# A change to a kernel

A Trainium2 kernel in raw Bass. Each change is traced through the code before it is run; then its result is given, and at the end why.

## The inputs

The reference program's inputs, by name, type and shape:

~~~text
x: float32 [3125, 256]
src: int32 [50000]
dst: int32 [50000]
L0_gnn_W_in: float32 [256, 256]
L0_gnn_b_in: float32 [256]
L0_gnn_W_out: float32 [256, 256]
L0_gnn_b_out: float32 [256]
L1_gnn_W0: float32 [256, 256]
L1_gnn_att_src0: float32 [1, 8, 32]
L1_gnn_att_dst0: float32 [1, 8, 32]
L1_gnn_b0: float32 [256]
L1_gnn_W1: float32 [64, 256]
L1_gnn_att_src1: float32 [1, 1, 64]
L1_gnn_att_dst1: float32 [1, 1, 64]
L1_gnn_b1: float32 [64]
L2_gnn_W: float32 [256, 256]
L2_gnn_att_src: float32 [4, 64]
L2_gnn_att_dst: float32 [4, 64]
L2_gnn_bias: float32 [256]
L3_gnn_weight: float32 [256, 256]
L3_gnn_attn_l: float32 [4, 64]
L3_gnn_attn_r: float32 [4, 64]
~~~

## The kernel

This version passes the check below. Parts that the changes do not touch are left out, as marked.

~~~python
import concourse.bass as bass
from concourse import mybir
from contextlib import ExitStack
F32 = mybir.dt.float32
I32 = mybir.dt.int32
ALU = mybir.AluOpType
ACT = mybir.ActivationFunctionType
AX = mybir.AxisListType
DVE_ENGINE = mybir.EngineType.DVE
PE_ENGINE = mybir.EngineType.PE
N, D, E = 3125, 256, 50000
P = 128
NT = -(-N // P)
NPAD = NT * P
NLAST = N - (NT - 1) * P
ET = -(-E // P)
STEPS = ET + NT - 1
HALF = 4
PAIRS = -(-STEPS // (2 * HALF))
GROUPS = 2 * PAIRS
TABLE = (GROUPS + 1) * HALF
TG = -(-ET // P)
PADF = 4096.0
RUN = -(-E // P)
RUNPAD = -(-RUN // 8) * 8
RLAST = E - (P - 1) * RUN
MAXH = 8
SW = D + 2 * MAXH
KSTEPS = 6
BIG = 3.0e38
EPS_LN = 1e-5
CH = 5
def gnn_kernel(nc, x_in, src_in, dst_in, win, b_in, wout, b_out, w0, as0, ad0, b0,
               w2, as2, ad2, b2, w3, al3, ar3, out):
    ctx = ExitStack()
    with ctx:
        def sb(name, shape, dt=F32):
            return ctx.enter_context(nc.sbuf_tensor(name, shape, dt))
        def pb(name, shape, dt=F32):
            return ctx.enter_context(nc.psum_tensor(name, shape, dt))
        phase_sems = []
        def sem(name):
            s = nc.alloc_semaphore(name=name)
            phase_sems.append(s)
            return s
        def end_phase():
            nc.clear_and_free_semaphores(phase_sems)
            nc.all_engine_barrier()
            phase_sems.clear()
        def dram(name, shape, dt=F32):
            return nc.dram_tensor(name, shape, dt, kind="Internal").ap()
# ... lines 52 to 60 left out
        def rows(t):
            return t.rearrange("(b p) d -> p b d", p=P)
        x = sb("x", [P, NT, D])
        feat = sb("feat", [P, NT * SW])
        acc = sb("acc", [P, NT * SW])
# ... lines 66 to 71 left out
        wraw = sb("wraw", [P, 3, 2, D])
        bias = sb("bias", [P, 4, D])
        att = sb("att", [P, 6, D])
        msg = sb("msg", [P, 2 * HALF, SW])
        onehot = sb("onehot", [P, 2, HALF, P])
        onehot_t = sb("onehot_t", [P, 2, HALF, P])
        z = sb("z", [P, 2, HALF, MAXH])
        node_ad = sb("node_ad", [P, NT * 2 * MAXH])
        node_ad3 = node_ad[:, :].rearrange("p (b w) -> p b w", w=2 * MAXH)
        wself = sb("wself", [P, NT, MAXH])
        mx = sb("mx", [P, NT, MAXH])
        idx_ring = sb("idx_ring", [P, 2 * HALF], I32)
        small_ring = sb("small_ring", [P, 2, HALF * MAXH])
        step_src = sb("step_src", [P, TABLE], I32)
        step_dst = sb("step_dst", [P, TABLE])
        step_tile = sb("step_tile", [1, TABLE], I32)
        run_src = sb("run_src", [P, RUNPAD], I32)
# ... lines 89 to 102 left out
        psum_a = pb("psum_a", [P, 4, 512])
        psum_t = pb("psum_t", [P, 2, 512])
        psum_e = pb("psum_e", [P, 2, 512])
# ... lines 106 to 109 left out
        SPAD = NT - 1 + TG * P + P
# ... lines 111 to 130 left out
        consts_set = sem("consts_set")
# ... lines 132 to 140 left out
        with nc.Block() as block:
            @block.sync
            def _(sp):
                sp.wait_ge(pads_set, 5)
                for k, a in enumerate((src_in, dst_in)):
                    full = (TG - 1) * P
                    sp.dma_start(raw_i[:, k, 0:TG - 1, :],
                                 a[0:full * P].rearrange("(g p e) -> p g e", p=P, e=P)).then_inc(rows_loaded, 16)
                    r = E // P - full
                    sp.dma_start(raw_i[0:r, k, TG - 1, :],
                                 a[full * P:(full + r) * P].rearrange("(p e) -> p e", e=P)).then_inc(rows_loaded, 16)
                    sp.dma_start(raw_i[r:r + 1, k, TG - 1, 0:E % P],
                                 a[E - E % P:E].rearrange("(p e) -> p e", p=1)).then_inc(rows_loaded, 16)
                whole = (P - 1) * RUN
                for dest, a, shift in ((run_src, src_in, 0), (cur_i, dst_in, 0)):
                    sp.dma_start(dest[0:P - 1, 0:RUN],
                                 a[0:whole].rearrange("(p e) -> p e", e=RUN)).then_inc(runs_loaded, 16)
                    sp.dma_start(dest[P - 1:P, 0:RLAST],
                                 a[whole:E].rearrange("(p e) -> p e", p=1)).then_inc(runs_loaded, 16)
                sp.dma_start(prev_i[0:1, 1:RUN], dst_in[0:RUN - 1].rearrange("(p e) -> p e", p=1)).then_inc(runs_loaded, 16)
                sp.dma_start(prev_i[1:P - 1, :], dst_in[RUN - 1:whole - 1].rearrange("(p e) -> p e", e=RUN)).then_inc(runs_loaded, 16)
                sp.dma_start(prev_i[P - 1:P, 0:RLAST], dst_in[whole - 1:E - 1].rearrange("(p e) -> p e", p=1)).then_inc(runs_loaded, 16)
            @block.scalar
            def _(act):
                act.dma_start(wraw[:, 0, :, :], win.rearrange("(k p) n -> p k n", p=P)).then_inc(w_loaded, 16)
                act.dma_start(wraw[:, 1, :, :], wout.rearrange("(k p) n -> p k n", p=P)).then_inc(w_loaded, 16)
                act.dma_start(wraw[:, 2, :, :], w0.rearrange("(k p) n -> p k n", p=P)).then_inc(w_loaded, 16)
                act.wait_ge(pads_set, 5)
                act.dma_start(x[:, 0:NT - 1, :], x_in[0:(NT - 1) * P, :].rearrange("(b p) d -> p b d", p=P)).then_inc(x_loaded, 16)
                act.dma_start(x[0:NLAST, NT - 1, :], x_in[(NT - 1) * P:N, :]).then_inc(x_loaded, 16)
                act.dma_start(weights[:, 3, :, :], w2.rearrange("(k p) n -> p k n", p=P)).then_inc(v_loaded, 16)
                act.dma_start(weights[:, 4, :, :], w3.rearrange("(k p) n -> p k n", p=P)).then_inc(v_loaded, 16)
                for k, a in enumerate((b_in, b_out, b0, b2)):
                    act.dma_start(bias[:, k, :], a.rearrange("(a n) -> a n", a=1).to_broadcast([P, D])).then_inc(v_loaded, 16)
                for k, a in enumerate((as0, ad0, as2, ad2, al3, ar3)):
                    act.dma_start(att[:, k, :], a.rearrange("(a n) -> a n", a=1).to_broadcast([P, D])).then_inc(v_loaded, 16)
                act.wait_ge(x_loaded, 32)
                act.wait_ge(v_loaded, 192)
                for w in range(3):
                    act.wait_ge(w_turned, w + 1)
                    nc.scalar.copy(weights[:, w, :, :], psum_a[:, w, :].rearrange("p (k n) -> p k n", k=2)).then_inc(w_copied, 1)
            @block.gpsimd
            def _(pool):
                nc.gpsimd.memset(raw_i[:, 0, :, :], 0).then_inc(pads_set, 1)
                nc.gpsimd.memset(raw_i[:, 1, :, :], int(PADF)).then_inc(pads_set, 1)
                nc.gpsimd.memset(x[:, NT - 1, :], 0.0).then_inc(pads_set, 1)
                nc.gpsimd.memset(run_src[:, :], 0).then_inc(pads_set, 1)
                nc.gpsimd.memset(tmp_i[:, 2560:3072 + RUN], -1).then_inc(pads_set, 1)
                nc.gpsimd.memset(ident[:, :], 0.0).then_inc(pool_step, 1)
                nc.gpsimd.memset(lower[:, :], 1.0).then_inc(pool_step, 1)
                nc.gpsimd.memset(ones[:, :], 1.0).then_inc(pool_step, 1)
                nc.gpsimd.memset(acc[:, 2048:2048 + 2 * SPAD], 0.0).then_inc(pool_step, 1)
                nc.gpsimd.iota(iota_i, pattern=[[1, 512]], base=0, channel_multiplier=0).then_inc(pool_step, 1)
                pool.wait_ge(pool_step, 5)
                nc.gpsimd.affine_select(out=ident[:, :], in_=ident[:, :], compare_op=ALU.not_equal, fill=1.0,
                                        base=0, pattern=[[-1, P]], channel_multiplier=1).then_inc(consts_set, 1)
                nc.gpsimd.affine_select(out=lower[:, :], in_=lower[:, :], compare_op=ALU.is_ge, fill=0.0,
                                        base=0, pattern=[[1, P]], channel_multiplier=-1).then_inc(consts_set, 1)
                for s in range(2 * HALF):
                    nc.gpsimd.memset(msg[:, s, D:D + 1], 1.0).then_inc(consts_set, 1)
            @block.tensor
            def _(pe):
                pe.wait_ge(consts_set, 10)
                pe.wait_ge(w_loaded, 48)
                for w in range(3):
                    for k in range(2):
                        for j in range(2):
                            last = nc.tensor.transpose(psum_a[:, w, k * D + j * P:k * D + (j + 1) * P],
                                                       wraw[:, w, j, k * P:(k + 1) * P], ident[:, :])
                    last.then_inc(w_turned, 1)
                pe.wait_ge(rows_float, 1)
                for k in range(2):
                    for g in range(TG):
                        last = nc.tensor.transpose(psum_t[:, k, g * P:(g + 1) * P], raw_f[:, k, g, :], ident[:, :])
                    last.then_inc(rows_turned, 1)
                pe.wait_ge(counted, 1)
                nc.tensor.matmul(psum_e[:, 0, 0:NT - 1], ones[:, :], cnt, start=True, stop=True).then_inc(cnt_summed, 1)
            @block.vector
            def _(dve):
                done = [0]
                def link(ins):
                    done[0] += 1
                    ins.then_inc(setup_chain, 1)
                    dve.wait_ge(setup_chain, done[0])
                V = nc.vector
# ... lines 226 to 266 left out
        def project(name, source, w):
# ... lines 268 to 279 left out
            with nc.Block() as block:
                @block.scalar
                def _(act):
                    with act.Fori(0, NT // CH) as c:
                        nc.scalar.copy(stage, src_flat[:, bass.ds(c * (CH * D), CH * D)]).then_inc(staged, 1)
                        act.wait_ge(turned, c + 1)
                        nc.scalar.copy(xt[:, 0:4 * D], turn).then_inc(copied, 1)
                        nc.scalar.copy(xt[:, 4 * D:5 * D], turn_e).then_inc(copied, 1)
                        act.wait_ge(product, c + 1)
                        act.sem_inc(gate, 1)
                        for t in range(CH):
                            nc.scalar.copy(feat[:, bass.ds(c * (CH * SW) + t * SW, D)],
                                           prod[:, t * D:(t + 1) * D]).then_inc(stored, 1)
                @block.tensor
                def _(pe):
                    with pe.Fori(0, NT // CH) as c:
                        pe.wait_ge(staged, c + 1)
                        for t in range(CH):
                            for k in range(2):
                                at = (2 * t + k) * P
                                o = turn[:, at:at + P] if t < 4 else turn_e[:, at - 8 * P:at - 7 * P]
                                last = nc.tensor.transpose(o, stage[:, at:at + P], ident[:, :])
                        last.then_inc(turned, 1)
                        pe.wait_ge(copied, c * 2 + 2)
                        for t in range(CH):
                            for k in range(2):
                                last = nc.tensor.matmul(prod[:, t * D:(t + 1) * D], xt[:, (2 * t + k) * P:(2 * t + k + 1) * P],
                                                        weights[:, w, k, :], start=(k == 0), stop=(k == 1))
                        last.then_inc(product, 1)
                        pe.wait_ge(stored, c * CH + CH)
        def edge_pass(name, table, heads, passes):
            width = D + heads if heads else D
            W = D + heads if heads else D + 1
            fetched = [sem(f"{name}_fetched{s}") for s in range(2 * HALF)]
            idx_copied = sem(name + "_e_idx_copied")
            gate = sem(name + "_e_gate")
            oh_ready = sem(name + "_e_oh_ready")
# ... lines 317 to 329 left out
            NSTEP = GROUPS * HALF
            why = "the tables are built with tiles in this range"
            def tile_of(engine, g, k):
                return nc.values_load(step_tile[0:1, bass.ds(g * HALF + k, 1)], engines=(engine,),
                                      min_val=0, max_val=NT - 1, skip_runtime_bounds_check_because=why)
            def loop_passes(eng, body):
                if passes == 1:
                    body(0)
                else:
                    with eng.Fori(0, passes) as r:
                        body(r)
            with nc.Block() as block:
                if not heads:
                    @block.sync
                    def _(sp):
                        def one(r):
                            sp.wait_ge(term_ready, r + 1)
                            sp.dma_start(rows(table), feat3[:, :, 0:D]).then_inc(table_ready, 16)
                        loop_passes(sp, one)
                        sp.wait_ge(table_ready, 16 * passes)
                @block.gpsimd
                def _(pool):
                    def one(r):
                        def group(i, a, first):
                            g = 2 * i + a
                            if not first:
                                pool.wait_ge(agg_done, r * NSTEP + (g - 1) * HALF)
                                pool.sem_inc(gate, 1)
                            nc.gpsimd.tensor_copy(idx_ring[:, a * HALF:(a + 1) * HALF],
                                                  step_src[:, bass.ds(g * HALF, HALF)]).then_inc(idx_copied, 1)
                            pool.wait_ge(idx_copied, r * GROUPS + g + 1)
                            pool.sem_inc(gate, 1)
                            for k in range(HALF):
                                s = a * HALF + k
                                pool.indirect_dma_start(
                                    out=msg[:, s, 0:width], out_offset=None, in_=table[:, :],
                                    in_offset=bass.IndirectOffsetOnAxis(ap=idx_ring[:, s:s + 1], axis=0)
                                ).then_inc(fetched[s], 16)
                        for a in range(2):
                            group(0, a, True)
                        with pool.Fori(1, PAIRS) as i:
                            for a in range(2):
                                group(i, a, False)
                        if passes > 1:
                            pool.wait_ge(table_ready, r * 16 + 16)
                    loop_passes(pool, one)
                @block.tensor
                def _(pe):
                    def one(r):
                        def turn(g, b):
                            pe.wait_ge(oh_ready, r * (GROUPS + 1) + g + 1)
                            for k in range(HALF):
                                last = nc.tensor.transpose(psum_t[:, b, k * P:(k + 1) * P], onehot[:, b, k, :], ident[:, :])
                            last.then_inc(t_done, 1)
                        def expand(g, b):
                            pe.wait_ge(oht_ready, g + 1)
                            for k in range(HALF):
                                tile = tile_of(PE_ENGINE, g, k)
                                last = nc.tensor.matmul(psum_e[:, b, k * 16:(k + 1) * 16], onehot_t[:, b, k, :],
                                                        node_ad[:, bass.ds(tile * 16, 16)], start=True, stop=True)
                            last.then_inc(ex_done, 1)
                        def group(i, a, first):
                            g = 2 * i + a
                            if heads:
                                if not (first and a == 0):
                                    pe.wait_ge(oht_ready, g)
                                turn(g + 1, 1 - a)
                                pe.wait_ge(wm_ready, g + 1)
                            else:
                                pe.wait_ge(oh_ready, r * (GROUPS + 1) + g + 1)
                            for k in range(HALF):
                                s = a * HALF + k
                                if not heads:
                                    pe.wait_ge(fetched[s], (r * PAIRS + i + 1) * 16)
                                if not (first and a == 0):
                                    pe.wait_ge(acc_done, r * NSTEP + (g - 1) * HALF + k + 1)
                                nc.tensor.matmul(psum_a[:, k, 0:W], onehot[:, a, k, :], msg[:, s, 0:W],
                                                 start=True, stop=True).then_inc(agg_done, 1)
                            if heads:
                                if not (first and a == 0):
                                    pe.wait_ge(z_ready, g)
                                expand(g + 1, 1 - a)
                        if heads:
                            turn(0, 0)
                            expand(0, 0)
                        elif passes > 1:
                            pe.wait_ge(acc_clear, r + 1)
                        for a in range(2):
                            group(0, a, True)
                        with pe.Fori(1, PAIRS) as i:
                            for a in range(2):
                                group(i, a, False)
                    loop_passes(pe, one)
                if heads:
                    @block.scalar
                    def _(act):
                        def copy_turned(g, b):
                            act.wait_ge(t_done, g + 1)
                            nc.scalar.copy(onehot_t[:, b, :, :].rearrange("p k e -> p (k e)"),
                                           psum_t[:, b, :]).then_inc(oht_ready, 1)
                        def group(i, a, first):
                            g = 2 * i + a
                            act.wait_ge(z_ready, g + 1)
                            nc.scalar.activation(msg[:, a * HALF:(a + 1) * HALF, D:D + heads], z[:, a, :, 0:heads],
                                                 ACT.Exp).then_inc(w_ready, 1)
                            if not (first and a == 0):
                                act.wait_ge(ex_done, g)
                            copy_turned(g + 1, 1 - a)
                        copy_turned(0, 0)
                        for a in range(2):
                            group(0, a, True)
                        with act.Fori(1, PAIRS) as i:
                            for a in range(2):
                                group(i, a, False)
                @block.vector
                def _(dve):
                    V = nc.vector
                    ZCH = 3
                    def one(r):
                        def make_onehot(g, b, k):
                            ins = V.tensor_scalar(onehot[:, b, k, :], iota_n[:, :], step_dst[:, bass.ds(g * HALF + k, 1)],
                                                  None, ALU.is_equal)
                            if k == HALF - 1:
                                ins.then_inc(oh_ready, 1)
                        def add_step(g, k, tile, nothing_before=False):
                            if not nothing_before:
                                dve.wait_ge(acc_done, r * NSTEP + g * HALF + k)
                            dve.wait_ge(agg_done, r * NSTEP + g * HALF + k + 1)
                            at = acc[:, bass.ds(tile * SW, W)]
                            V.tensor_tensor(at, at, psum_a[:, k, 0:W], ALU.add).then_inc(acc_done, 1)
                        def scores(g, i, a):
                            for k in range(HALF):
                                dve.wait_ge(fetched[a * HALF + k], (i + 1) * 16)
                            dve.wait_ge(ex_done, g + 1)
                            ex = psum_e[:, a, 0:HALF * 16].rearrange("p (k w) -> p k w", w=16)
                            zz = z[:, a, :, 0:heads]
                            V.tensor_tensor(zz, msg[:, a * HALF:(a + 1) * HALF, D:D + heads],
                                            ex[:, :, 0:heads], ALU.add).then_inc(chain, 1)
                            dve.wait_ge(chain, g * ZCH + 1)
                            V.scalar_tensor_tensor(out=zz, in0=zz, scalar=0.2, in1=zz,
                                                   op0=ALU.mult, op1=ALU.max).then_inc(chain, 1)
                            dve.wait_ge(chain, g * ZCH + 2)
                            V.tensor_tensor(zz, zz, ex[:, :, 8:8 + heads], ALU.subtract).then_inc(chain, 1)
                            dve.wait_ge(chain, g * ZCH + 3)
                            V.tensor_scalar(zz, zz, 0.0, None, ALU.min).then_inc(z_ready, 1)
                        def weigh(g, a):
                            dve.wait_ge(w_ready, g + 1)
                            m = msg[:, a * HALF:(a + 1) * HALF, 0:D].rearrange("p k (h c) -> p k h c", h=heads)
                            w = msg[:, a * HALF:(a + 1) * HALF, D:D + heads].unsqueeze(3).to_broadcast(
                                [P, HALF, heads, D // heads])
                            V.tensor_tensor(m, m, w, ALU.mult).then_inc(wm_ready, 1)
                        def group(i, a, first):
                            g = 2 * i + a
                            adds = not (first and a == 0)
                            if adds:
                                tiles = [tile_of(DVE_ENGINE, g - 1, k) for k in range(HALF)]
                            if heads:
                                scores(g, i, a)
                            for k in range(HALF):
                                if adds:
                                    add_step(g - 1, k, tiles[k], first and k == 0)
                                make_onehot(g + 1, 1 - a, k)
                            if heads:
                                weigh(g, a)
                        if passes > 1:
                            V.memset(acc[:, :], 0.0).then_inc(acc_clear, 1)
                            dve.wait_ge(acc_clear, r + 1)
                        for k in range(HALF):
                            make_onehot(0, 0, k)
                        for a in range(2):
                            group(0, a, True)
                        with dve.Fori(1, PAIRS) as i:
                            for a in range(2):
                                group(i, a, False)
                        tiles = [tile_of(DVE_ENGINE, GROUPS - 1, k) for k in range(HALF)]
                        for k in range(HALF):
                            add_step(GROUPS - 1, k, tiles[k])
                        dve.wait_ge(acc_done, r * NSTEP + NSTEP)
                        if heads:
                            return
                        ECH = 4
# ... lines 511 to 533 left out
        with nc.Block() as block:
            @block.vector
            def _(dve):
                V = nc.vector
                V.tensor_tensor(feat3[:, :, 0:D], feat3[:, :, 0:D],
                                bias[:, 0, :].unsqueeze(1).to_broadcast([P, NT, D]), ALU.add).then_inc(e0_ready, 1)
                dve.wait_ge(e0_done, 1)
                V.tensor_scalar(tmp[:, :], tmp[:, :], 1.0, None, ALU.add).then_inc(c0, 1)
                dve.wait_ge(c0, 1)
                V.reciprocal(tmp[:, :], tmp[:, :]).then_inc(c0, 1)
                dve.wait_ge(c0, 2)
                V.tensor_tensor(total[:, :, :], feat3[:, :, 0:D], tmp3, ALU.mult).then_inc(h0_ready, 1)
            @block.scalar
            def _(act):
                act.wait_ge(e0_ready, 1)
                nc.scalar.activation(tmp3, feat3[:, :, 0:D], ACT.Exp, scale=-1.0).then_inc(e0_done, 1)
            @block.sync
            def _(sp):
                sp.wait_ge(h0_ready, 1)
                sp.dma_start(rows(t_term), total[:, :, :]).then_inc(h0_stored, 16)
                sp.wait_ge(h0_stored, 16)
# ... lines 555 to 557 left out
        def norm_steps(link, ask_act, y):
            V = nc.vector
            link(V.tensor_reduce(stat[:, 0, :], y, AX.X, ALU.add))
            link(V.tensor_scalar(stat[:, 1, :], stat[:, 0, :], 1.0 / D, None, ALU.mult))
            ask_act(V.tensor_tensor(y, y, stat[:, 1, :].unsqueeze(2).to_broadcast([P, NT, D]), ALU.subtract))
            link(V.tensor_reduce(stat[:, 2, :], tmp3, AX.X, ALU.add))
            ask_act(V.tensor_scalar(stat[:, 3, :], stat[:, 2, :], 1.0 / D, EPS_LN, ALU.mult, ALU.add))
            link(V.reciprocal(stat[:, 0, :], stat[:, 3, :]))
            link(V.tensor_tensor(x[:, :, :], y, stat[:, 0, :].unsqueeze(2).to_broadcast([P, NT, D]), ALU.mult))
        def finish(name, kind, nh=0, bias_row=0):
# ... lines 568 to 571 left out
            with nc.Block() as block:
                @block.vector
                def _(dve):
                    V = nc.vector
                    n = [0, 0]
                    def link(ins):
                        n[0] += 1
                        ins.then_inc(chain, 1)
                        dve.wait_ge(chain, n[0])
                    def ask_act(ins):
                        n[1] += 1
                        ins.then_inc(asked, 1)
                        dve.wait_ge(answered, n[1])
# ... lines 585 to 628 left out
                def _(act):
                    k = 0
                    if kind == "elu":
                        k += 1
                        act.wait_ge(asked, k)
                        nc.scalar.activation(tmp3, tmp3, ACT.Exp).then_inc(answered, 1)
                    if kind == "edges":
                        k += 1
                        act.wait_ge(asked, k)
                        nc.scalar.activation(mx[:, :, 0:nh], mx[:, :, 0:nh], ACT.Exp).then_inc(answered, 1)
                    act.wait_ge(asked, k + 1)
                    nc.scalar.activation(tmp3, total[:, :, :], ACT.Square).then_inc(answered, 1)
                    act.wait_ge(asked, k + 2)
                    nc.scalar.activation(stat[:, 3, :], stat[:, 3, :], ACT.Sqrt).then_inc(answered, 1)
                    if kind == "edges":
                        act.wait_ge(asked, k + 3)
                        act.dma_start(out[0:(NT - 1) * P, :].rearrange("(b p) d -> p b d", p=P), x[:, 0:NT - 1, :]).then_inc(stored, 16)
                        act.dma_start(out[(NT - 1) * P:N, :], x[0:NLAST, NT - 1, :]).then_inc(stored, 16)
                        act.wait_ge(stored, 32)
        def coefficients(name, nh, att_s, att_d, t_feat, t_score, right_in_table=False):
# ... lines 649 to 654 left out
            with nc.Block() as block:
                @block.vector
                def _(dve):
                    V = nc.vector
                    n = [0]
                    def link(ins):
                        n[0] += 1
                        ins.then_inc(chain, 1)
                        dve.wait_ge(chain, n[0])
                    for row, sink in ((att_s, src_score), (att_d, dst_score)):
                        link(V.tensor_tensor(tmp3, feat3[:, :, 0:D], att[:, row, :].unsqueeze(1).to_broadcast([P, NT, D]), ALU.mult))
                        link(V.tensor_reduce(sink, tmp3.rearrange("p b (h c) -> p b h c", h=nh), AX.X, ALU.add))
                    V.tensor_copy(feat3[:, :, D:D + nh], dst_score if right_in_table else src_score).then_inc(ready, 1)
                @block.sync
                def _(sp):
                    sp.wait_ge(ready, 1)
                    sp.dma_start(rows(t_feat), feat3[:, :, 0:D + nh]).then_inc(stored, 16)
                    sp.dma_start(rows(t_score), mx[:, :, 0:nh]).then_inc(stored, 16)
                    sp.wait_ge(stored, 32)
        def maxima(name, nh, t_score, t_mx):
            fetched = [sem(f"{name}_mf{s}") for s in range(2 * HALF)]
            idx_copied = sem(name + "_m_idx")
            gate = sem(name + "_m_gate")
            gate_dve = sem(name + "_m_gate_dve")
# ... lines 679 to 695 left out
            with nc.Block() as block:
                @block.gpsimd
                def _(pool):
                    def group(i, a, first):
                        g = 2 * i + a
                        if not first:
                            pool.wait_ge(moved, g - 1)
                            pool.sem_inc(gate, 1)
                        nc.gpsimd.tensor_copy(idx_ring[:, a * HALF:(a + 1) * HALF],
                                              run_src[:, bass.ds(g * HALF, HALF)]).then_inc(idx_copied, 1)
                        pool.wait_ge(idx_copied, g + 1)
                        pool.sem_inc(gate, 1)
                        for k in range(HALF):
                            s = a * HALF + k
                            pool.indirect_dma_start(
                                out=small_ring[:, a, k * nh:(k + 1) * nh], out_offset=None, in_=t_score[:, :],
                                in_offset=bass.IndirectOffsetOnAxis(ap=idx_ring[:, s:s + 1], axis=0)
                            ).then_inc(fetched[s], 16)
                    for a in range(2):
                        group(0, a, True)
                    with pool.Fori(1, RUNPAD // (2 * HALF)) as i:
                        for a in range(2):
                            group(i, a, False)
                    pool.wait_ge(stored, 16)
                    for b in range(NT):
                        pool.indirect_dma_start(
                            out=mx[:, b, 0:nh], out_offset=None, in_=t_mx[:, :],
                            in_offset=bass.IndirectOffsetOnAxis(ap=last_edge[:, b:b + 1], axis=0)).then_inc(got, 16)
                @block.sync
                def _(sp):
                    sp.wait_ge(scores_ready, 1)
                    sp.dma_start(t_mx.rearrange("(p j) h -> p (j h)", p=P), scan_s).then_inc(stored, 16)
                    sp.wait_ge(stored, 16)
                @block.tensor
                def _(pe):
                    pe.wait_ge(scanned, 1)
                    nc.tensor.transpose(psum_e[0:nh, 0, 0:P], carry[:, 0, 0:nh], ident[:, :])
                    nc.tensor.transpose(psum_e[0:nh, 1, 0:P], carry[:, 1, 0:nh], ident[:, :]).then_inc(turned, 1)
                    pe.wait_ge(carried, 1)
                    nc.tensor.transpose(psum_a[:, 0, 0:nh], carry[0:nh, 2, 0:P], ident[0:nh, 0:nh]).then_inc(back, 1)
                @block.scalar
                def _(act):
                    act.wait_ge(asked, 1)
                    nc.scalar.activation(wself[:, :, 0:nh], wself[:, :, 0:nh], ACT.Exp).then_inc(answered, 1)
                @block.vector
                def _(dve):
                    V = nc.vector
                    n = [0]
                    def link(ins):
                        n[0] += 1
                        ins.then_inc(chain, 1)
                        dve.wait_ge(chain, n[0])
                    with dve.Fori(0, RUNPAD // (2 * HALF)) as i:
                        for a in range(2):
                            for k in range(HALF):
                                dve.wait_ge(fetched[a * HALF + k], i * 16 + 16)
                            dve.sem_inc(gate_dve, 1)
                            V.tensor_copy(edge_s[:, bass.ds((2 * i + a) * (HALF * nh), HALF * nh)],
                                          small_ring[:, a, 0:HALF * nh]).then_inc(moved, 1)
                    dve.wait_ge(moved, RUNPAD // HALF)
                    for h in range(nh):
                        V.tensor_tensor_scan(scan3[:, :, h], run_cut[:, :], edge3[:, 0:RUN, h], -BIG,
# ... lines 758 to 793 left out
        def last_edges():
            chain = sem("le_chain")
            summed = sem("le_summed")
            with nc.Block() as block:
                @block.tensor
                def _(pe):
                    nc.tensor.matmul(psum_a[:, 0, 0:NT], lower[:, :], deg[:, :], start=True, stop=True).then_inc(summed, 1)
                    nc.tensor.matmul(psum_a[:, 1, 0:NT], ones[:, :], deg[:, :], start=True, stop=True).then_inc(summed, 1)
                @block.vector
                def _(dve):
                    V = nc.vector
                    n = [0]
                    def link(ins):
                        n[0] += 1
                        ins.then_inc(chain, 1)
                        dve.wait_ge(chain, n[0])
                    dve.wait_ge(summed, 2)
                    link(V.memset(stat[:, 1, :], 0.0))
                    link(V.tensor_copy(stat[:, 3, :], psum_a[:, 1, 0:NT]))
                    link(V.tensor_tensor_scan(stat[:, 0, :], stat[:, 3, :], stat[:, 1, :], 0.0, ALU.add, ALU.add))
                    link(V.tensor_tensor(stat[:, 0, :], stat[:, 0, :], stat[:, 3, :], ALU.subtract))
                    link(V.tensor_tensor(stat[:, 0, :], stat[:, 0, :], psum_a[:, 0, 0:NT], ALU.add))
                    link(V.tensor_scalar(stat[:, 0, :], stat[:, 0, :], -1.0, 0.0, ALU.add, ALU.max))
                    link(V.tensor_copy(last_edge[:, :], stat[:, 0, :]))
                    link(V.tensor_scalar(no_edge[:, :], deg[:, :], 0.0, None, ALU.is_gt))
                    link(V.tensor_scalar(no_edge[:, :], no_edge[:, :], 2.0, -1.0, ALU.mult, ALU.add))
                    link(V.tensor_scalar(no_edge[:, :], no_edge[:, :], BIG, None, ALU.mult))
# ... lines 821 to 853 left out
            def _(pool):
                for b in range(NT):
                    pool.indirect_dma_start(out=acc3[:, b, 0:D + 4], out_offset=None, in_=t_h3[:, :],
                                            in_offset=bass.IndirectOffsetOnAxis(ap=head_dst[:, b:b + 1], axis=0)).then_inc(top_got, 16)
                    pool.indirect_dma_start(out=mx[:, b, 0:4], out_offset=None, in_=t_al3[:, :],
                                            in_offset=bass.IndirectOffsetOnAxis(ap=head_src[:, b:b + 1], axis=0)).then_inc(top_got, 16)
                pool.wait_ge(top_got, 2 * NT * 16)
# ... lines 861 to 863 left out
_INS = ['x', 'src', 'dst', 'L0_gnn_W_in', 'L0_gnn_b_in', 'L0_gnn_W_out', 'L0_gnn_b_out', 'L1_gnn_W0',
        'L1_gnn_att_src0', 'L1_gnn_att_dst0', 'L1_gnn_b0', 'L2_gnn_W', 'L2_gnn_att_src', 'L2_gnn_att_dst',
        'L2_gnn_bias', 'L3_gnn_weight', 'L3_gnn_attn_l', 'L3_gnn_attn_r']
def kernel(**inputs):
# ... lines 868 to 873 left out
    for name in _INS:
# ... lines 875 to 878 left out
        args.append(nc.dram_tensor(f"in_{name}", a.shape, _mybir.dt.from_np(a.dtype), kind="ExternalInput").ap())
    out = nc.dram_tensor("out", (3125, 256), _mybir.dt.float32, kind="ExternalOutput").ap()
# ... lines 881 to 884 left out
~~~

## The check

Each version is built for the chip and then run in the instruction-level simulator with its race detector on. The run must end, and the outputs must be finite and agree with the reference within bounds. A version can fail by a data race, a semaphore race, a deadlock, NaN or inf, wrong values, a read of memory that it has not written, or a refusal by the build. The simulator fills memory that was never written with NaN and refuses most reads of bytes that still belong to an earlier tile.

## Change 1, to the kernel above

~~~diff
--- before.py
+++ after.py
@@ -16,13 +16,17 @@
 ET = -(-E // P)
 STEPS = ET + NT - 1
 HALF = 4
-PAIRS = -(-STEPS // (2 * HALF))
-GROUPS = 2 * PAIRS
-TABLE = (GROUPS + 1) * HALF
+RING = 4
+TURNS = -(-STEPS // (RING * HALF))
+GROUPS = RING * TURNS
+TABLE = (GROUPS + RING) * HALF
 TG = -(-ET // P)
 PADF = 4096.0
 RUN = -(-E // P)
 RUNPAD = -(-RUN // 8) * 8
+MRING = 7
+MTURNS = RUNPAD // (MRING * HALF)
+assert MTURNS * MRING * HALF == RUNPAD
 RLAST = E - (P - 1) * RUN
 MAXH = 8
 SW = D + 2 * MAXH
@@ -72,7 +76,7 @@
         wraw = sb("wraw", [P, 3, 2, D])
         bias = sb("bias", [P, 4, D])
         att = sb("att", [P, 6, D])
-        msg = sb("msg", [P, 2 * HALF, SW])
+        msg = sb("msg", [P, RING * HALF, SW])
         onehot = sb("onehot", [P, 2, HALF, P])
         onehot_t = sb("onehot_t", [P, 2, HALF, P])
         z = sb("z", [P, 2, HALF, MAXH])
@@ -80,8 +84,8 @@
         node_ad3 = node_ad[:, :].rearrange("p (b w) -> p b w", w=2 * MAXH)
         wself = sb("wself", [P, NT, MAXH])
         mx = sb("mx", [P, NT, MAXH])
-        idx_ring = sb("idx_ring", [P, 2 * HALF], I32)
-        small_ring = sb("small_ring", [P, 2, HALF * MAXH])
+        idx_ring = sb("idx_ring", [P, MRING * HALF], I32)
+        small_ring = sb("small_ring", [P, MRING, HALF * MAXH])
         step_src = sb("step_src", [P, TABLE], I32)
         step_dst = sb("step_dst", [P, TABLE])
         step_tile = sb("step_tile", [1, TABLE], I32)
@@ -196,11 +200,11 @@
                                         base=0, pattern=[[-1, P]], channel_multiplier=1).then_inc(consts_set, 1)
                 nc.gpsimd.affine_select(out=lower[:, :], in_=lower[:, :], compare_op=ALU.is_ge, fill=0.0,
                                         base=0, pattern=[[1, P]], channel_multiplier=-1).then_inc(consts_set, 1)
-                for s in range(2 * HALF):
+                for s in range(RING * HALF):
                     nc.gpsimd.memset(msg[:, s, D:D + 1], 1.0).then_inc(consts_set, 1)
             @block.tensor
             def _(pe):
-                pe.wait_ge(consts_set, 10)
+                pe.wait_ge(consts_set, 2 + RING * HALF)
                 pe.wait_ge(w_loaded, 48)
                 for w in range(3):
                     for k in range(2):
@@ -310,7 +314,7 @@
         def edge_pass(name, table, heads, passes):
             width = D + heads if heads else D
             W = D + heads if heads else D + 1
-            fetched = [sem(f"{name}_fetched{s}") for s in range(2 * HALF)]
+            fetched = [sem(f"{name}_fetched{a}") for a in range(RING)]
             idx_copied = sem(name + "_e_idx_copied")
             gate = sem(name + "_e_gate")
             oh_ready = sem(name + "_e_oh_ready")
@@ -350,13 +354,8 @@
                 @block.gpsimd
                 def _(pool):
                     def one(r):
-                        def group(i, a, first):
-                            g = 2 * i + a
-                            if not first:
-                                pool.wait_ge(agg_done, r * NSTEP + (g - 1) * HALF)
-                                pool.sem_inc(gate, 1)
-                            nc.gpsimd.tensor_copy(idx_ring[:, a * HALF:(a + 1) * HALF],
-                                                  step_src[:, bass.ds(g * HALF, HALF)]).then_inc(idx_copied, 1)
+                        def group(i, a):
+                            g = RING * i + a
                             pool.wait_ge(idx_copied, r * GROUPS + g + 1)
                             pool.sem_inc(gate, 1)
                             for k in range(HALF):
@@ -364,12 +363,10 @@
                                 pool.indirect_dma_start(
                                     out=msg[:, s, 0:width], out_offset=None, in_=table[:, :],
                                     in_offset=bass.IndirectOffsetOnAxis(ap=idx_ring[:, s:s + 1], axis=0)
-                                ).then_inc(fetched[s], 16)
-                        for a in range(2):
-                            group(0, a, True)
-                        with pool.Fori(1, PAIRS) as i:
-                            for a in range(2):
-                                group(i, a, False)
+                                ).then_inc(fetched[a], 16)
+                        with pool.Fori(0, TURNS) as i:
+                            for a in range(RING):
+                                group(i, a)
                         if passes > 1:
                             pool.wait_ge(table_ready, r * 16 + 16)
                     loop_passes(pool, one)
@@ -389,57 +386,80 @@
                                                         node_ad[:, bass.ds(tile * 16, 16)], start=True, stop=True)
                             last.then_inc(ex_done, 1)
                         def group(i, a, first):
-                            g = 2 * i + a
+                            g = RING * i + a
                             if heads:
                                 if not (first and a == 0):
                                     pe.wait_ge(oht_ready, g)
-                                turn(g + 1, 1 - a)
+                                turn(g + 1, (a + 1) % 2)
                                 pe.wait_ge(wm_ready, g + 1)
                             else:
                                 pe.wait_ge(oh_ready, r * (GROUPS + 1) + g + 1)
+                                pe.wait_ge(fetched[a], (r * TURNS + i + 1) * (16 * HALF))
                             for k in range(HALF):
                                 s = a * HALF + k
-                                if not heads:
-                                    pe.wait_ge(fetched[s], (r * PAIRS + i + 1) * 16)
                                 if not (first and a == 0):
                                     pe.wait_ge(acc_done, r * NSTEP + (g - 1) * HALF + k + 1)
-                                nc.tensor.matmul(psum_a[:, k, 0:W], onehot[:, a, k, :], msg[:, s, 0:W],
+                                nc.tensor.matmul(psum_a[:, k, 0:W], onehot[:, a % 2, k, :], msg[:, s, 0:W],
                                                  start=True, stop=True).then_inc(agg_done, 1)
                             if heads:
                                 if not (first and a == 0):
                                     pe.wait_ge(z_ready, g)
-                                expand(g + 1, 1 - a)
+                                expand(g + 1, (a + 1) % 2)
                         if heads:
                             turn(0, 0)
                             expand(0, 0)
                         elif passes > 1:
                             pe.wait_ge(acc_clear, r + 1)
-                        for a in range(2):
+                        for a in range(RING):
                             group(0, a, True)
-                        with pe.Fori(1, PAIRS) as i:
-                            for a in range(2):
+                        with pe.Fori(1, TURNS) as i:
+                            for a in range(RING):
                                 group(i, a, False)
                     loop_passes(pe, one)
-                if heads:
-                    @block.scalar
-                    def _(act):
-                        def copy_turned(g, b):
-                            act.wait_ge(t_done, g + 1)
-                            nc.scalar.copy(onehot_t[:, b, :, :].rearrange("p k e -> p (k e)"),
-                                           psum_t[:, b, :]).then_inc(oht_ready, 1)
-                        def group(i, a, first):
-                            g = 2 * i + a
-                            act.wait_ge(z_ready, g + 1)
-                            nc.scalar.activation(msg[:, a * HALF:(a + 1) * HALF, D:D + heads], z[:, a, :, 0:heads],
-                                                 ACT.Exp).then_inc(w_ready, 1)
-                            if not (first and a == 0):
-                                act.wait_ge(ex_done, g)
-                            copy_turned(g + 1, 1 - a)
+                @block.scalar
+                def _(act):
+                    def copy_indices(g, a):
+                        nc.scalar.copy(idx_ring[:, a * HALF:(a + 1) * HALF],
+                                       step_src[:, bass.ds(g * HALF, HALF)]).then_inc(idx_copied, 1)
+                    def indices_only(r):
+                        for a in range(RING):
+                            copy_indices(a, a)
+                        with act.Fori(1, TURNS) as i:
+                            for a in range(RING):
+                                g = RING * i + a
+                                act.wait_ge(agg_done, r * NSTEP + (g - RING + 1) * HALF)
+                                act.sem_inc(gate, 1)
+                                copy_indices(g, a)
+                    def copy_turned(g, b):
+                        act.wait_ge(t_done, g + 1)
+                        nc.scalar.copy(onehot_t[:, b, :, :].rearrange("p k e -> p (k e)"),
+                                       psum_t[:, b, :]).then_inc(oht_ready, 1)
+                    def group(i, a, first):
+                        g = RING * i + a
+                        act.wait_ge(z_ready, g + 1)
+                        nc.scalar.activation(msg[:, a * HALF:(a + 1) * HALF, D:D + heads], z[:, a % 2, :, 0:heads],
+                                             ACT.Exp).then_inc(w_ready, 1)
+                        if not (first and a == 0):
+                            act.wait_ge(ex_done, g)
+                        copy_turned(g + 1, (a + 1) % 2)
+                        if not (first and a == 0):
+                            act.wait_ge(agg_done, g * HALF)
+                            act.sem_inc(gate, 1)
+                            copy_indices(g - 1 + RING, (a - 1) % RING)
+                    if not heads:
+                        if passes == 1:
+                            indices_only(0)
+                        else:
+                            with act.Fori(0, passes) as r:
+                                indices_only(r)
+                    else:
+                        for a in range(RING):
+                            copy_indices(a, a)
                         copy_turned(0, 0)
-                        for a in range(2):
+                        for a in range(RING):
                             group(0, a, True)
-                        with act.Fori(1, PAIRS) as i:
-                            for a in range(2):
+                        with act.Fori(1, TURNS) as i:
+                            for a in range(RING):
                                 group(i, a, False)
                 @block.vector
                 def _(dve):
@@ -458,11 +478,10 @@
                             at = acc[:, bass.ds(tile * SW, W)]
                             V.tensor_tensor(at, at, psum_a[:, k, 0:W], ALU.add).then_inc(acc_done, 1)
                         def scores(g, i, a):
-                            for k in range(HALF):
-                                dve.wait_ge(fetched[a * HALF + k], (i + 1) * 16)
+                            dve.wait_ge(fetched[a], (i + 1) * (16 * HALF))
                             dve.wait_ge(ex_done, g + 1)
-                            ex = psum_e[:, a, 0:HALF * 16].rearrange("p (k w) -> p k w", w=16)
-                            zz = z[:, a, :, 0:heads]
+                            ex = psum_e[:, a % 2, 0:HALF * 16].rearrange("p (k w) -> p k w", w=16)
+                            zz = z[:, a % 2, :, 0:heads]
                             V.tensor_tensor(zz, msg[:, a * HALF:(a + 1) * HALF, D:D + heads],
                                             ex[:, :, 0:heads], ALU.add).then_inc(chain, 1)
                             dve.wait_ge(chain, g * ZCH + 1)
@@ -479,7 +498,7 @@
                                 [P, HALF, heads, D // heads])
                             V.tensor_tensor(m, m, w, ALU.mult).then_inc(wm_ready, 1)
                         def group(i, a, first):
-                            g = 2 * i + a
+                            g = RING * i + a
                             adds = not (first and a == 0)
                             if adds:
                                 tiles = [tile_of(DVE_ENGINE, g - 1, k) for k in range(HALF)]
@@ -488,7 +507,7 @@
                             for k in range(HALF):
                                 if adds:
                                     add_step(g - 1, k, tiles[k], first and k == 0)
-                                make_onehot(g + 1, 1 - a, k)
+                                make_onehot(g + 1, (a + 1) % 2, k)
                             if heads:
                                 weigh(g, a)
                         if passes > 1:
@@ -496,10 +515,10 @@
                             dve.wait_ge(acc_clear, r + 1)
                         for k in range(HALF):
                             make_onehot(0, 0, k)
-                        for a in range(2):
+                        for a in range(RING):
                             group(0, a, True)
-                        with dve.Fori(1, PAIRS) as i:
-                            for a in range(2):
+                        with dve.Fori(1, TURNS) as i:
+                            for a in range(RING):
                                 group(i, a, False)
                         tiles = [tile_of(DVE_ENGINE, GROUPS - 1, k) for k in range(HALF)]
                         for k in range(HALF):
@@ -672,7 +691,7 @@
                     sp.dma_start(rows(t_score), mx[:, :, 0:nh]).then_inc(stored, 16)
                     sp.wait_ge(stored, 32)
         def maxima(name, nh, t_score, t_mx):
-            fetched = [sem(f"{name}_mf{s}") for s in range(2 * HALF)]
+            fetched = [sem(f"{name}_mf{a}") for a in range(MRING)]
             idx_copied = sem(name + "_m_idx")
             gate = sem(name + "_m_gate")
             gate_dve = sem(name + "_m_gate_dve")
@@ -696,26 +715,18 @@
             with nc.Block() as block:
                 @block.gpsimd
                 def _(pool):
-                    def group(i, a, first):
-                        g = 2 * i + a
-                        if not first:
-                            pool.wait_ge(moved, g - 1)
-                            pool.sem_inc(gate, 1)
-                        nc.gpsimd.tensor_copy(idx_ring[:, a * HALF:(a + 1) * HALF],
-                                              run_src[:, bass.ds(g * HALF, HALF)]).then_inc(idx_copied, 1)
-                        pool.wait_ge(idx_copied, g + 1)
+                    def group(i, a):
+                        pool.wait_ge(idx_copied, i * MRING + a + 1)
                         pool.sem_inc(gate, 1)
                         for k in range(HALF):
                             s = a * HALF + k
                             pool.indirect_dma_start(
                                 out=small_ring[:, a, k * nh:(k + 1) * nh], out_offset=None, in_=t_score[:, :],
                                 in_offset=bass.IndirectOffsetOnAxis(ap=idx_ring[:, s:s + 1], axis=0)
-                            ).then_inc(fetched[s], 16)
-                    for a in range(2):
-                        group(0, a, True)
-                    with pool.Fori(1, RUNPAD // (2 * HALF)) as i:
-                        for a in range(2):
-                            group(i, a, False)
+                            ).then_inc(fetched[a], 16)
+                    with pool.Fori(0, MTURNS) as i:
+                        for a in range(MRING):
+                            group(i, a)
                     pool.wait_ge(stored, 16)
                     for b in range(NT):
                         pool.indirect_dma_start(
@@ -735,6 +746,16 @@
                     nc.tensor.transpose(psum_a[:, 0, 0:nh], carry[0:nh, 2, 0:P], ident[0:nh, 0:nh]).then_inc(back, 1)
                 @block.scalar
                 def _(act):
+                    def copy_indices(i, a):
+                        nc.scalar.copy(idx_ring[:, a * HALF:(a + 1) * HALF],
+                                       run_src[:, bass.ds((i * MRING + a) * HALF, HALF)]).then_inc(idx_copied, 1)
+                    for a in range(MRING):
+                        copy_indices(0, a)
+                    with act.Fori(1, MTURNS) as i:
+                        for a in range(MRING):
+                            act.wait_ge(moved, (i - 1) * MRING + a + 1)
+                            act.sem_inc(gate, 1)
+                            copy_indices(i, a)
                     act.wait_ge(asked, 1)
                     nc.scalar.activation(wself[:, :, 0:nh], wself[:, :, 0:nh], ACT.Exp).then_inc(answered, 1)
                 @block.vector
@@ -745,12 +766,11 @@
                         n[0] += 1
                         ins.then_inc(chain, 1)
                         dve.wait_ge(chain, n[0])
-                    with dve.Fori(0, RUNPAD // (2 * HALF)) as i:
-                        for a in range(2):
-                            for k in range(HALF):
-                                dve.wait_ge(fetched[a * HALF + k], i * 16 + 16)
+                    with dve.Fori(0, MTURNS) as i:
+                        for a in range(MRING):
+                            dve.wait_ge(fetched[a], (i + 1) * 16 * HALF)
                             dve.sem_inc(gate_dve, 1)
-                            V.tensor_copy(edge_s[:, bass.ds((2 * i + a) * (HALF * nh), HALF * nh)],
+                            V.tensor_copy(edge_s[:, bass.ds((MRING * i + a) * (HALF * nh), HALF * nh)],
                                           small_ring[:, a, 0:HALF * nh]).then_inc(moved, 1)
                     dve.wait_ge(moved, RUNPAD // HALF)
                     for h in range(nh):
~~~

### Trace

1. The hunks, in order:
 - Constants: `RING = 4`, `TURNS`, `GROUPS`, `TABLE`, `MRING = 7`, `MTURNS`.
 - `msg` goes to 16 slots, `idx_ring` to 28 columns, `small_ring` to 7 rows.
 - Setup: 16 memsets of the ones column, with the PE wait at `2 + RING * HALF`.
 - `edge_pass`: `fetched` is one semaphore per ring row.
 - `edge_pass` Pool: the index `tensor_copy` and the `agg_done` wait go; one `Fori(0, TURNS)`.
 - `edge_pass` PE: ring of four, banks and one-hots by `a % 2`, and one wait per group on `fetched[a]`.
 - `edge_pass` Activation: the block now always exists and copies indices, through `indices_only` or at the tail of `group`.
 - `edge_pass` Vector: same ring, `z` and `psum_e` by `a % 2`.
 - `maxima`: seven rows, index copies moved to Activation, waits on `fetched[a]` at multiples of 64.

2. Constants. NT = 25, ET = 391, STEPS = 415. The old PAIRS is 52 and GROUPS 104; the new TURNS is ceil(415/16) = 26 and GROUPS is again 104. TABLE goes from 420 to 432. RUNPAD = 392 = 14 * 7 * 4, so the assert holds. NSTEP = 416.

3. Space. `msg` grows by 8 * 272 * 4 = 8704 bytes per partition, `small_ring` by 640, `idx_ring` by 80, and the tables by 48 each. Several buffers are in lines left out, so no total can be formed.

4. Setup count. `consts_set` receives two `affine_select` increments and 16 memset increments, which is 18. The PE waits for 2 + 16 = 18, so every ones column is written before the PE goes on.

5. Do the new table columns hold written data? With heads, the last copy is at g = 103: `copy_indices(g - 1 + RING, ...)` is group 106, columns 424 to 427, inside 432. The writers of `step_src` are in lines left out, so whether they cover up to TABLE cannot be read here. Those indices are never used by a gather, since Pool stops at group 103.

6. The Activation copy of int32. ScalarE computes in fp32, and its SBUF reads and writes are legal. Node and edge row numbers lie far below 2^24, so even a conversion there and back would be exact.

7. Parity of two-deep buffers. g = 4i + a, so g mod 2 = a mod 2. `onehot[:, a % 2]` is what `make_onehot(g, ...)` filled, as group g-1 passes `(a + 1) % 2` of its own a. At a = 3 the next is 0, and group g+1 reads 0. `psum_e` and `z` follow the same rule.

8. Heads, ring reuse. The tail of `group` waits `agg_done >= g * HALF`, then writes slot (a-1) % 4 with group g+3. Take g = 1: the wait is 4, so group 0's matmuls are complete. They need `wm_ready` 1, which needs `scores(0)` to have seen `fetched[0]` at 64. Hence gather 0 has read slot 0 and has landed. Pool's gather of group 4 waits `idx_copied` 5, which is precisely this copy, so msg slots 0 to 3 are free as well. Middle trip g = 50: the wait is 200, slot 1 gets group 53, and the same chain applies.

9. Heads, can it stall? Before `z_ready` g+1 Vector needs gather g, whose indices Activation copied in its group g-3. The wait for `agg_done` g * 4 needs `wm_ready` g, from Exp g-1, already issued, and `acc_done` of group g-2, which Vector adds in its group g-1 before `weigh`. Nothing in this chain waits on Activation's later work, so no cycle arises.

10. `fetched[a]` is shared by four gathers in flight. The waits are for 64 * (i + 1), the full sum of all four. Could the next turn's increments fill the count? The next turn's gathers need `idx_copied`, which follows the `agg_done` that followed the full count. Within a pass the answer is no.

11. `maxima`. Turn 1, a = 0: Activation waits `moved` 1, so row 0 was copied out after `fetched[0]` reached 64. Then it writes slot 0, and Pool waits `idx_copied` 8. Last turn i = 13, a = 6: the wait is `moved` 91, `idx_copied` ends at 98 and `moved` ends at 98 = RUNPAD // HALF. Each value agrees.

12. `gate` in `edge_pass` and in `maxima` is now raised by both Pool and Activation. No printed line waits on it, so no printed wait can be met by either increment. Left as a small doubt.

13. No heads, inside one pass. At g = 4 the wait is `r * NSTEP + 4`, which means group 0 is aggregated. The PE took `fetched[0]` at 64 before that matmul, so slot 0's read is over. At g = 103 the wait is `r * NSTEP + 400`: groups 0 to 99 are aggregated, and slot 3 (group 99's) takes group 103. Within the pass the order is sound.

14. No heads, from pass r to pass r+1. The Activation code is `with act.Fori(0, passes) as r: indices_only(r)`, and `indices_only` begins with `for a in range(RING): copy_indices(a, a)` with no wait. What protects slot 0 at r = 1? Activation's last wait was `agg_done >= 400`, for groups 0 to 99. Slot 0 then holds group 100's indices, slot 1 those of 101, slot 2 of 102, slot 3 of 103, just written by Activation itself.

15. Look for an ordering elsewhere. Pool's gather of group 100 waits `idx_copied` 101 and reads `idx_ring[:, 0:1]` to `idx_ring[:, 3:4]` through its DMAs. Its completion is seen only by the PE at `fetched[0]` = 26 * 64 = 1664, before `agg_done` passes 400. Activation never waits for that. Pool's `table_ready` wait at the pass end holds Pool alone. In the old code it also held the index copy, because Pool performed that copy; the move to Activation dropped that protection. The Vector lines after the last add are partly left out, but a wait on Vector cannot hold Activation, whose whole program in this branch is printed.

16. Consequence by numbers. After copying group 103, Activation at once writes groups 0, 1, 2, 3 of the next pass into slots 0 to 3. Pool cannot even start gather 103 before that last copy raises `idx_copied` to 104, and nothing makes its index read come before the overwrite of slot 3. The same four slots are read by gathers 100 to 103 with no order against the writes. If the write wins, groups 100 to 103 fetch rows of the wrong edges, finite but wrong. The call sites are left out, but the `passes > 1` code and `KSTEPS = 6` show this branch belongs to the propagation steps.

17. Weighing. The shared `gate`, the unseen table fill and the unseen space total stay small doubts. The firm finding is the unguarded `copy_indices(a, a)` at the start of the second pass against the gathers of groups 100 to 103 in `idx_ring`. No order exists on any schedule, so the race detector should report it before the outputs are compared; wrong values would be the later form. Forecast: a data race on `idx_ring` in the pass without heads.

Verdict before the run: it fails with a data race (chance of passing: 5 in 100).

### Result

The version failed with a data race.

~~~text
RaceCondition: Single-core race (core 0)
READ(acc) without proper synchronization with prior op WRITE(acc) which is DVE instruction #169, but this READ is only synchronized with DVE instructions through #167.
Prior Instruction I-1146 : DVE TensorTensor out=[dt.float32@acc_set:R[DVE_tmp_1151][[6800, 128], [1, 257]]] in=[dt.float32@acc_set:R[DVE_tmp_1151][[6800, 128], [1, 257]], dt.float32@psum_a_set+1536:[[2048, 128], [1, 257]]] op=AluOpType.add  update:S[diffuse_e_acc_done]++1
Current Instruction I-1169 : DVE TensorTensor out=[dt.float32@acc_set:R[DVE_tmp_1174][[6800, 128], [1, 257]]] in=[dt.float32@acc_set:R[DVE_tmp_1174][[6800, 128], [1, 257]], dt.float32@psum_a_set:[[2048, 128], [1, 257]]] op=AluOpType.add  update:S[diffuse_e_acc_done]++1
~~~

## Trying a fix

The message names two Vector adds of `diffuse_e`, both on `acc`: I-1146, instruction #169, reads `psum_a_set+1536` (k = 3); I-1169 reads bank 0 (k = 0 of the next group) but is synchronized only through #167. The k = 3 add had waited for k = 2, hence #167. `add_step` skips its `acc_done` wait on `first and k == 0`. With two peeled groups that meant group 1, the first add; `for a in range(RING): group(0, a, True)` adds groups 2 and 3. A repair limits the skip to a = 1; the other printed uses of `first` already test `a == 0`.

Step 14's fault is separate and still open: `copy_indices(a, a)` needs `agg_done` at `r * NSTEP`, after which every earlier gather has landed. Waiting on Activation, the writer, covers all four slots.

~~~diff
--- before.py
+++ after.py
@@ -423,4 +423,5 @@
                                        step_src[:, bass.ds(g * HALF, HALF)]).then_inc(idx_copied, 1)
                     def indices_only(r):
+                        act.wait_ge(agg_done, r * NSTEP)
                         for a in range(RING):
                             copy_indices(a, a)
@@ -507,5 +508,5 @@
                             for k in range(HALF):
                                 if adds:
-                                    add_step(g - 1, k, tiles[k], first and k == 0)
+                                    add_step(g - 1, k, tiles[k], first and a == 1 and k == 0)
                                 make_onehot(g + 1, (a + 1) % 2, k)
                             if heads:
~~~

Groups 2 and 3 now wait for `acc_done` 4 and 8, which the preceding adds supply. The new Activation wait is zero in pass 0; later it needs 416 matmuls per earlier pass, whose indices are already copied, so no cycle arises. No semaphore or space is added. Phases behind this first failure remain untested: columns 416 to 427 of `step_src` may be unwritten, and `maxima` has not been shown to run. These doubts are smaller than the evidence for the two cures. Chance of passing: 80 in 100.

The patched version passed the check.

The run confirms that both waits together pass the check; the patched version was not run on a chip. No run tested either hunk alone, so the `idx_ring` wait rests on the code. The patch orders both pairs and keeps the change. It orders a little more than the ring needs: slot 0 could be rewritten once group 100 is aggregated, yet all four slots wait for group 103.

## Why change 1 failed

The check requires that a Vector read of what an earlier Vector add wrote follow a wait or an explicit drain that covers that add's completion; the message reports a breach of this on `acc`. Before the change group 2 ran inside `Fori` with `first` false, so its first add waited for `acc_done`. On a chip, `make_onehot(2, 0, 3)` stands between the two adds, and the Trainium skill's VectorE page measured that one intervening DVE op removes the stale read. This pair is therefore probably only a checker objection; not run.

For `idx_ring` the rule is that the gathers' reads of a slot must be ordered before its rewrite; here the completion of the gathers, seen through `agg_done`, gives that order. An `idx_copied` wait on Pool does not order those reads before Activation's next write.

The trace in hindsight. The forecast of a data race was right, but by a wrong cause. Steps 14 to 16 decided it with the index overwrite between passes. Step 17 is false in its forecast, "a data race on `idx_ring` in the pass without heads": the detector stopped on `acc`. Step 7 checked parity, but no step tested `first and k == 0` at a = 2 and 3.

The `idx_ring` finding follows from the printed code where `passes` is above 1. The call that sets `passes` is left out, so that much is inferred from `KSTEPS = 6` and the `passes > 1` code, and no run shows the fault.

The patched version also shows that the doubts on space, table fill and `gate` do not fail this check. Steps 3 and 5 rested on left-out lines.

To carry over. When a ring is deepened and its peeled prologue grows from two groups to more, re-evaluate every `first` condition for each new a, above all one that skips a same-engine wait. When a copy moves to another engine, also check its first write of the next pass.
